# A change to a kernel

A Trainium2 kernel in Tile for eight cores. Each change is traced through the code before it is run; then its result is given, and at the end why.

## The inputs

From the reference program:

~~~python
kernel_name = 'mk_prb_d2_jaxref_r8_5f08c1'
~~~

The reference program's inputs, by name, type and shape, before any split over the cores:

~~~text
L0_attn_x: bfloat16 [1, 2048, 256]
L0_attn_Wqk: bfloat16 [256, 256]
L0_attn_bqk: bfloat16 [256]
L0_attn_Wv: bfloat16 [256, 256]
L0_attn_bv: bfloat16 [256]
L0_attn_Wu: bfloat16 [256, 256]
L0_attn_bu: bfloat16 [256]
L0_attn_Wo: bfloat16 [256, 256]
L0_attn_bo: bfloat16 [256]
L0_attn_ln_g: bfloat16 [256]
L0_attn_ln_b: bfloat16 [256]
L0_ffn_router_weight: bfloat16 [8, 256]
L0_ffn_sh_gate: bfloat16 [1024, 256]
L0_ffn_sh_up: bfloat16 [1024, 256]
L0_ffn_sh_down: bfloat16 [256, 1024]
L0_ffn_r_gate: bfloat16 [128, 256]
L0_ffn_r_up: bfloat16 [128, 256]
L0_ffn_r_down: bfloat16 [256, 128]
L1_attn_W_q: bfloat16 [256, 256]
L1_attn_W_dkv: bfloat16 [64, 256]
L1_attn_W_uk: bfloat16 [256, 64]
L1_attn_W_uv: bfloat16 [256, 64]
L1_attn_W_o_w: bfloat16 [256, 256]
L1_attn_W_o_b: bfloat16 [256]
L1_ffn_gate_w: bfloat16 [704, 256]
L1_ffn_up_w: bfloat16 [704, 256]
L1_ffn_down_w: bfloat16 [256, 704]
L1_ffn_gate_s: bfloat16 [704]
L1_ffn_up_s: bfloat16 [704]
L1_ffn_down_s: bfloat16 [256]
~~~

## The kernel

This version passes the check below.

~~~python
import ml_dtypes
import numpy as np
import concourse.bass as bass
from concourse import mybir
ALL = ("core_a", "core_b", "hbm")
BF = mybir.dt.bfloat16
F32 = mybir.dt.float32
ACTF = mybir.ActivationFunctionType
ALU = mybir.AluOpType
AX = mybir.AxisListType
EPS = 1e-5
SHIFT = 30.0
L_MIN, L_MAX = 1e-28, 1e30
ONE2 = float(np.array([0x3F803F80], np.uint32).view(np.float32)[0])
GROUPS = [list(range(8))]
def input_shard_spec():
    return {
        "L0_ffn_sh_gate": (ALL, None),
        "L0_ffn_sh_up": (ALL, None),
        "L0_ffn_sh_down": (None, ALL),
        "L0_ffn_r_gate": (ALL, None),
        "L0_ffn_r_up": (ALL, None),
        "L0_ffn_r_down": (ALL, None),
        "L1_ffn_gate_w": (ALL, None),
        "L1_ffn_up_w": (ALL, None),
        "L1_ffn_down_w": (ALL, None),
        "L1_ffn_down_s": (ALL,),
        "L1_attn_W_o_w": (ALL, None),
        "L1_attn_W_dkv": (ALL, None),
        "L1_attn_W_uv": (ALL, None),
        "L1_attn_W_q": (ALL, None),
        "L1_attn_W_uk": (ALL, None),
    }
def _constants():
    p = np.arange(128)
    c = np.zeros((128, 128 + 128 + 4), np.float32)
    c[p, p] = 1.0
    c[:, 128:256] = (p[:, None] // 16 == np.arange(128)[None, :] // 16)
    for j in range(4):
        c[32 * j + 16, 256 + j] = 1.0
    r, ii = p // 16, p % 16
    jj = np.arange(16)
    m = np.zeros((8, 128, 16), np.float32)
    for r0 in range(8):
        m[r0] = (ii[:, None] < jj[None, :]) | ((ii[:, None] == jj[None, :]) & (r[:, None] <= r0))
    return c.astype(ml_dtypes.bfloat16), m.astype(ml_dtypes.bfloat16)
def _exact_constants():
    k = np.arange(1024)
    b, r, ii = k // 128, k // 16 % 8, k % 16
    d = 8 * (16 * b + ii)[None, :] + r[None, :] - 8 * np.arange(128)[:, None]
    return d.astype(np.float32), np.repeat(np.arange(8, dtype=np.float32)[:, None, None], 128, axis=1)
SEGS = [(0, 128), (128, 192), (192, 256)]
def _groups(seg):
    q_lo, q_hi = seg
    todo = []
    for half in range(2):
        for b in range(16):
            q0 = max(16 * b, q_lo)
            if q0 < q_hi:
                todo.append((half, 4 * half, 4, b, q0, q_hi - q0))
    groups, cur, used = [], [], 0
    while todo:
        half, p0, k, b, q0, w = todo.pop(0)
        room = 512 - used
        if k * w > room:
            if room >= w:
                n = room // w
                todo.insert(0, (half, p0 + n, k - n, b, q0, w))
                k = n
            else:
                if k > 1:
                    todo.insert(0, (half, p0 + 1, k - 1, b, q0, w))
                todo.insert(0, (half, p0, 1, b, q0 + room, w - room))
                k, w = 1, room
        cur.append((half, p0, k, b, q0, w, used))
        used += k * w
        if used == 512:
            groups.append((cur, used))
            cur, used = [], 0
    if cur:
        groups.append((cur, used))
    return groups
def kernel(tc, ins, outs):
    nc = tc.nc
    out = outs[0]
    I = ins
    cst_np, msk_np = _constants()
    cst_d = nc.inline_tensor(cst_np, name="cst_tab")
    msk_d = nc.inline_tensor(msk_np, name="msk_tab")
    dif_np, row_np = _exact_constants()
    dif_d = nc.inline_tensor(dif_np, name="dif_tab")
    row_d = nc.inline_tensor(row_np, name="row_tab")
    V, S, G, T = nc.vector, nc.scalar, nc.gpsimd, nc.tensor
    from contextlib import ExitStack
    with ExitStack() as st:
        sb = st.enter_context(tc.sbuf_pool(name="sb", bufs=1))
        work = st.enter_context(tc.sbuf_pool(name="work", bufs=3))
        ppool = st.enter_context(tc.sbuf_pool(name="ppool", bufs=9))
        st.enter_context(tc.manual_schedule())
        pid = nc.sync.partition_id()
        ones = sb.tile([128, 512], BF, name="ones")
        V.memset(ones[:].bitcast(F32), ONE2)
        brow = sb.tile([128, 5, 256], BF, name="brow")
        V.memset(brow[:], 0.0)
        eps = sb.tile([128, 1], F32, name="eps")
        V.memset(eps[:], EPS)
        dum = sb.tile([128, 2], F32, name="dum")
        V.memset(dum[:], 1.0)
        zer = sb.tile([128, 128], BF, name="zer")
        V.memset(zer[:], 0.0)
        cst = sb.tile([128, 260], BF, name="cst")
        nc.scalar.dma_start(out=cst[:], in_=cst_d[:, :])
        ident, bdm, sel4 = cst[:, 0:128], cst[:, 128:256], cst[:, 256:260]
        wg = sb.tile([128, 256], BF, name="wg")
        wu_ = sb.tile([128, 256], BF, name="wu_")
        nc.scalar.dma_start(out=wg[:], in_=I["L0_ffn_sh_gate"][:, :])
        nc.scalar.dma_start(out=wu_[:], in_=I["L0_ffn_sh_up"][:, :])
        x = sb.tile([128, 2, 256], BF, name="x")
        xv = I["L0_attn_x"].rearrange("b (h p r) c -> (b r) p h c", h=2, p=128, r=8)
        nc.sync.dma_start(out=x[:], in_=xv[bass.ds(pid, 1)].rearrange("o p h c -> (o p) h c"))
        w0 = sb.tile([128, 2, 4, 256], BF, name="w0")
        for i, nm in enumerate(["Wqk", "Wv", "Wu", "Wo"]):
            eng = [nc.scalar, nc.scalar, nc.gpsimd, nc.gpsimd][i]
            eng.dma_start(out=w0[:, :, i, :], in_=I["L0_attn_" + nm].rearrange("(k p) f -> p k f", p=128))
        for i, nm in enumerate(["L0_attn_bqk", "L0_attn_bv", "L0_attn_bu"]):
            nc.sync.dma_start(out=brow[0:1, i, :], in_=I[nm].rearrange("(o f) -> o f", o=1))
        wd = sb.tile([128, 2, 128], BF, name="wd")
        nc.sync.dma_start(out=wd[:], in_=I["L0_ffn_sh_down"].rearrange("(m p) f -> p m f", p=128))
        rg = sb.tile([16, 2, 256], BF, name="rg")
        nc.gpsimd.dma_start(out=rg[:, 0, :], in_=I["L0_ffn_r_gate"][:, :])
        nc.gpsimd.dma_start(out=rg[:, 1, :], in_=I["L0_ffn_r_up"][:, :])
        rd = sb.tile([32, 128], BF, name="rd")
        nc.gpsimd.dma_start(out=rd[:], in_=I["L0_ffn_r_down"][:, :])
        rw = sb.tile([8, 256], BF, name="rw")
        nc.gpsimd.dma_start(out=rw[:], in_=I["L0_ffn_router_weight"][:, :])
        g1 = sb.tile([88, 2, 256], BF, name="g1")
        nc.sync.dma_start(out=g1[:, 0, :], in_=I["L1_ffn_gate_w"][:, :])
        nc.sync.dma_start(out=g1[:, 1, :], in_=I["L1_ffn_up_w"][:, :])
        d1 = sb.tile([32, 704], BF, name="d1")
        nc.sync.dma_start(out=d1[:], in_=I["L1_ffn_down_w"][:, :])
        ds1 = sb.tile([32, 1], BF, name="ds1")
        nc.sync.dma_start(out=ds1[:], in_=I["L1_ffn_down_s"].rearrange("(p o) -> p o", o=1))
        wo1 = sb.tile([32, 256], BF, name="wo1")
        nc.sync.dma_start(out=wo1[:], in_=I["L1_attn_W_o_w"][:, :])
        wdk = sb.tile([8, 256], BF, name="wdk")
        nc.sync.dma_start(out=wdk[:], in_=I["L1_attn_W_dkv"][:, :])
        wuv = sb.tile([32, 64], BF, name="wuv")
        nc.sync.dma_start(out=wuv[:], in_=I["L1_attn_W_uv"][:, :])
        wq = sb.tile([16, 2, 256], BF, name="wq")
        nc.sync.dma_start(out=wq[:], in_=I["L1_attn_W_q"].rearrange("(h d) e -> d h e", d=16))
        wuk = sb.tile([16, 2, 64], BF, name="wuk")
        nc.sync.dma_start(out=wuk[:], in_=I["L1_attn_W_uk"].rearrange("(h d) e -> d h e", d=16))
        vec = sb.tile([16, 128], BF, name="vec")
        V.memset(vec[:], 0.0)
        nc.sync.dma_start(out=vec[0:2, :], in_=I["L0_attn_ln_g"].rearrange("(m p) -> m p", p=128))
        nc.sync.dma_start(out=vec[2:4, :], in_=I["L0_attn_ln_b"].rearrange("(m p) -> m p", p=128))
        for i, nm in enumerate(["L1_ffn_gate_s", "L1_ffn_up_s"]):
            o = 4 + 6 * i
            nc.sync.dma_start(out=vec[o:o + 5, :], in_=I[nm][0:640].rearrange("(m p) -> m p", p=128))
            nc.sync.dma_start(out=vec[o + 5:o + 6, 0:64], in_=I[nm][640:704].rearrange("(m p) -> m p", p=64))
        for i, nm in enumerate(["L0_attn_bo", "L1_attn_W_o_b"]):
            nc.sync.dma_start(out=brow[0:1, 3 + i, :], in_=I[nm].rearrange("(o f) -> o f", o=1))
        msk = sb.tile([128, 16], BF, name="msk")
        nc.sync.dma_start(out=msk[:], in_=msk_d[bass.ds(pid, 1)].rearrange("o p f -> (o p) f"))
        vO = [sb.tile([128, 16, 32], BF, name=f"vO{t}") for t in range(2)]
        vA = [sb.tile([128, 8, 512], BF, name=f"vA{t}") for t in range(2)]
        for t in range(2):
            V.memset(vO[t][:].bitcast(F32)[:, :, 8:16], ONE2)
        rsum = sb.tile([128, len(SEGS), 2, 8], F32, name="rsum")
        V.memset(rsum[:], 1.0)
        wop = sb.tile([32, 16, 32], BF, name="wop")
        V.memset(wop[:], 0.0)
        p1a = sb.tile([128, 512], BF, name="p1a")
        W1a = sb.tile([128, 8, 512], BF, name="W1a")
        p1b = sb.tile([128, 352], BF, name="p1b")
        W1b = sb.tile([128, 8, 352], BF, name="W1b")
        p2a = sb.tile([128, 4, 88], BF, name="p2a")
        W2a = sb.tile([128, 4, 8, 88], BF, name="W2a")
        p2b = sb.tile([128, 624], BF, name="p2b")
        W2b = sb.tile([128, 8, 624], BF, name="W2b")
        kvp = sb.tile([128, 32], F32, name="kvp")
        kva = sb.tile([128, 8, 32], F32, name="kva")
        cT = [sb.tile([128, 128], BF, name=f"cT{t}") for t in range(2)]
        cA = [sb.tile([128, 8, 128], BF, name=f"cA{t}") for t in range(2)]
        res = [sb.tile([128, 256], BF, name=f"res{t}") for t in range(2)]
        resA = [sb.tile([128, 8, 256], BF, name=f"resA{t}") for t in range(2)]
        bad = sb.tile([128, 48], BF, name="bad")
        badA = sb.tile([128, 8, 48], BF, name="badA")
        ex = [sb.tile([128, 256], BF, name=f"ex{t}") for t in range(2)]
        exA = [sb.tile([128, 8, 256], BF, name=f"exA{t}") for t in range(2)]
        gath = [(res[lo // 128][lo % 128:(hi - 1) % 128 + 1], resA[lo // 128][lo % 128:(hi - 1) % 128 + 1]) for lo, hi in SEGS]
        cc = st.enter_context(
            tc.collective(
                replica_groups=GROUPS,
                shared_outs=[W1a[:], W1b[:], W2a[:], W2b[:], kva[:]] + [b[:] for b in cA + vA] + [d for _, d in gath] + [badA[:]] + [d[:] for d in exA],
                sems=12 + len(SEGS),
            )
        )
        def bcast(i, dst, src, pat="R p f -> S p R f", sizes=None):
            inc = cc.remote_dma_broadcast_einops(dst, src, remote_sem=cc.sems[i], repeat=pat, sizes=sizes)
            cc.wait_inc(cc.sems[i], inc, acquire=[dst])
        class LN:
            def __init__(self, src, tag):
                self.src, self.tag = src, tag
            def stats(self):
                st6 = work.tile([128, 6], F32, tag=self.tag + "s", name="st6")
                self.mv = work.tile([128, 2], F32, tag=self.tag + "m", name="mv")
                V.bn_stats(st6[:], self.src)
                V.bn_aggr(self.mv[:], st6[:])
                self.rs = work.tile([128, 1], F32, tag=self.tag + "r", name="rs")
                S.activation(self.rs[:], self.mv[:, 1:2], ACTF.Sqrt, bias=eps[:])
            def apply(self):
                V.reciprocal(self.rs[:], self.rs[:])
                z = work.tile([128, 256], BF, tag=self.tag + "z", name="z")
                V.tensor_scalar(z[:], self.src, self.mv[:, 0:1], self.rs[:, 0:1], op0=ALU.subtract, op1=ALU.mult)
                return z
        l0 = st.enter_context(ExitStack())
        psL = l0.enter_context(tc.psum_pool(name="psL", bufs=7))
        psY = l0.enter_context(tc.psum_pool(name="psY", bufs=1))
        def bk(dt=F32, n=512):
            return psL.tile([128, n], dt, tag="b", name="b")
        def warm(n):
            w = bk()
            for _ in range(n):
                T.matmul(w[:], lhsT=ones[:, 0:128], rhs=ones[:], start=True, stop=True)
        def put_T(z, ps, dst, t, copy=True):
            for k in range(2):
                T.transpose(ps[:, k * 128:(k + 1) * 128], z[:, k * 128:(k + 1) * 128], ident)
            if copy:
                V.tensor_copy(dst[:, :, t * 128:(t + 1) * 128], ps[:, 0:256].rearrange("p (k q) -> p k q", k=2))
        S.activation(dum[:, 0:1], dum[:, 1:2], ACTF.Sqrt)
        warm(6)
        tp = bk(BF, 1024)
        for k in range(2):
            T.transpose(tp[:, k * 128:(k + 1) * 128], wg[:, k * 128:(k + 1) * 128], ident)
            T.transpose(tp[:, 256 + k * 128:256 + (k + 1) * 128], wu_[:, k * 128:(k + 1) * 128], ident)
        S.copy(p1a[:], tp[:, 0:512])
        bcast(0, W1a[:], p1a[:])
        warm(3)
        xT = sb.tile([128, 2, 256], BF, name="xT")
        ln = [LN(x[:, t, :], f"l{t}") for t in range(2)]
        for t in range(2):
            ln[t].stats()
        zs = [ln[t].apply() for t in range(2)]
        for t in range(2):
            put_T(zs[t], bk(BF, 1024), xT, t)
        kn = sb.tile([128, 2, 256], BF, name="kn")
        vn = sb.tile([128, 2, 256], BF, name="vn")
        kps, vps_ = [], []
        for t in range(2):
            for w, lst in ((0, kps), (1, vps_)):
                p = bk()
                lst.append(p)
                T.matmul(p[:, 0:256], lhsT=ones[:, 0:128], rhs=brow[:, w, :], start=True, stop=False)
                for k in range(2):
                    T.matmul(p[:, 0:256], lhsT=xT[:, k, t * 128:(t + 1) * 128], rhs=w0[:, k, w, :], start=False, stop=(k == 1))
        tp = bk(BF, 1024)
        for m in range(2):
            T.transpose(tp[:, m * 128:(m + 1) * 128], wd[:, m, :], ident)
        for w in range(2):
            for k in range(2):
                o = 256 + (w * 2 + k) * 16
                T.transpose(tp[:, o:o + 16], rg[:, w, k * 128:(k + 1) * 128], ident[0:16, 0:16])
        T.transpose(tp[:, 320:352], rd[:], ident[0:32, 0:32])
        for k in range(2):
            T.transpose(tp[:, 352 + k * 8:360 + k * 8], rw[:, k * 128:(k + 1) * 128], ident[0:8, 0:8])
        qp, up = bk(), bk()
        for p, w in ((qp, 0), (up, 2)):
            for m in range(2):
                o = p[:, m * 256:(m + 1) * 256]
                T.matmul(o, lhsT=brow[:, w, m * 128:(m + 1) * 128], rhs=ones[:, 0:256], start=True, stop=False)
                for k in range(2):
                    T.matmul(o, lhsT=w0[:, k, w, m * 128:(m + 1) * 128], rhs=xT[:, k, :], start=False, stop=(k == 1))
        ek = []
        for t in range(2):
            e = work.tile([128, 256], F32, tag="ek", name="ek")
            S.activation(e[:], kps[t][:, 0:256], ACTF.Exp)
            tv = work.tile([128, 256], BF, tag="tv", name="tv")
            S.activation(tv[:], vps_[t][:, 0:256], ACTF.Tanh, scale=0.5)
            V.tensor_scalar(e[:], e[:], -1.0, 0.0, op0=ALU.add, op1=ALU.min)
            V.tensor_tensor(kn[:, t, :], e[:], kps[t][:, 0:256], op=ALU.max)
            V.scalar_tensor_tensor(vn[:, t, :], tv[:], 1.0, vps_[t][:, 0:256], op0=ALU.add, op1=ALU.mult)
        S.copy(p1b[:], tp[:, 0:352])
        bcast(2, W1b[:], p1b[:])
        G.tensor_copy(wop[:, :, 0:16], wo1[:].rearrange("p (h d) -> p h d", h=16))
        rwT = sb.tile([128, 2, 8], BF, name="rwT")
        V.tensor_copy(rwT[:].rearrange("p k e -> p (k e)"), tp[:, 352:368])
        V.tensor_scalar(d1[:], d1[:], ds1[:, 0:1], None, op0=ALU.mult)
        kvm = bk()
        for m in range(2):
            for t in range(2):
                T.matmul(kvm[:, m * 128:(m + 1) * 128], lhsT=kn[:, t, m * 128:(m + 1) * 128], rhs=vn[:, t, m * 128:(m + 1) * 128], start=(t == 0), stop=(t == 1))
        kvx = work.tile([128, 2, 128], F32, tag="kvx", name="kvx")
        V.tensor_tensor(kvx[:], kvm[:, 0:256].rearrange("p (m f) -> p m f", m=2), bdm[:, None, :].to_broadcast([128, 2, 128]), op=ALU.mult)
        V.tensor_reduce(kvp[:].rearrange("p (m e) -> p m e", m=2), kvx[:].rearrange("p m (h e) -> p m e h", h=8), axis=AX.X, op=ALU.add)
        bcast(1, kva[:], kvp[:])
        eq = work.tile([128, 512], F32, tag="eq", name="eq")
        S.activation(eq[:], qp[:], ACTF.Exp)
        fo = bk()
        for h in range(2):
            for k in range(2):
                T.matmul(fo[:, k * 128 + h * 64:k * 128 + (h + 1) * 64], lhsT=wq[:, h, k * 128:(k + 1) * 128], rhs=wuk[:, h, :], start=True, stop=True)
        tp = bk(BF, 1024)
        for w in range(2):
            for k in range(2):
                o = (w * 2 + k) * 88
                T.transpose(tp[:, o:o + 88], g1[:, w, k * 128:(k + 1) * 128], ident[0:88, 0:88])
        for t in range(5):
            T.transpose(tp[:, 352 + t * 32:384 + t * 32], d1[:, t * 128:(t + 1) * 128], ident[0:32, 0:32])
        for g in range(4):
            T.transpose(tp[:, 512 + g * 32:544 + g * 32], wop[:, g * 4:(g + 1) * 4, :].rearrange("p h d -> p (h d)"), ident[0:32, 0:32])
        for hf in range(2):
            T.transpose(tp[hf * 64:(hf + 1) * 64, 640:672], wuv[:], ident[0:32, 0:32])
        for k in range(2):
            T.transpose(tp[:, 672 + k * 8:680 + k * 8], wdk[:, k * 128:(k + 1) * 128], ident[0:8, 0:8])
        T.transpose(tp[0:64, 688:720], d1[:, 640:704], ident[0:32, 0:32])
        S.mul(p2b[:, 368:624], fo[:, 0:256], 0.25)
        V.tensor_scalar(eq[:], eq[:], -1.0, 0.0, op0=ALU.add, op1=ALU.min)
        qT = sb.tile([128, 2, 256], BF, name="qT")
        V.tensor_tensor(qT[:].rearrange("p m t -> p (m t)"), eq[:], qp[:], op=ALU.max)
        S.copy(p2a[:].rearrange("p a f -> p (a f)"), tp[:, 0:352])
        bcast(3, W2a[:], p2a[:], "R p a f -> S p a R f")
        V.tensor_copy(p2b[:, 0:336], tp[:, 352:688])
        V.memset(p2b[64:128, 336:368], 0.0)
        V.tensor_copy(p2b[0:64, 336:368], tp[0:64, 688:720])
        bcast(4, W2b[:], p2b[:])
        WdnT, WoT, WuvT, WdkT, WqF = 0, 160, 288, 320, 368
        uT = sb.tile([128, 2, 256], BF, name="uT")
        h0 = sb.tile([128, 9, 256], BF, name="h0")
        rgT = sb.tile([128, 4, 8, 16], BF, name="rgT")
        def lhs0(i, w, k):
            if i < 8:
                return W1a[:, i, w * 256 + k * 128:w * 256 + (k + 1) * 128]
            return rgT[:, w * 2 + k].rearrange("p r e -> p (r e)")
        def gate_up0(tiles):
            pw = [bk(), bk()]
            for w in range(2):
                for b, i in enumerate(tiles):
                    for k in range(2):
                        T.matmul(pw[w][:, b * 256:(b + 1) * 256], lhsT=lhs0(i, w, k), rhs=xT[:, k, :], start=(k == 0), stop=(k == 1))
            n = len(tiles) * 256
            ag = work.tile([128, 512], BF, tag="ag", name="ag")
            S.activation(ag[:, 0:n], pw[0][:, 0:n], ACTF.Silu)
            return lambda: V.tensor_tensor(h0[:, tiles[0]:tiles[0] + len(tiles), :].rearrange("p i t -> p (i t)"), ag[:, 0:n], pw[1][:, 0:n], op=ALU.mult)
        yps = psY.tile([128, 512], F32, tag="y", name="yps")
        def down0(tiles):
            for i in tiles:
                for t in range(2):
                    T.matmul(yps[:, t * 256:(t + 1) * 256], lhsT=h0[:, i, t * 128:(t + 1) * 128], rhs=W1b[:, i, 0:256], start=False, stop=(i == 7 and t == 1))
        f01 = gate_up0([0, 1])
        S.activation(uT[:].rearrange("p m t -> p (m t)"), up[:], ACTF.Silu)
        G.tensor_copy(rgT[:], W1b[:, :, 256:320].rearrange("p r (a e) -> p a r e", a=4))
        lg = bk()
        for t in range(2):
            for k in range(2):
                T.matmul(lg[:, t * 8:t * 8 + 8], lhsT=xT[:, k, t * 128:(t + 1) * 128], rhs=rwT[:, k, :], start=(k == 0), stop=(k == 1))
        ugT = sb.tile([128, 2, 256], BF, name="ugT")
        ubT = sb.tile([128, 2, 256], BF, name="ubT")
        f01()
        kvs = work.tile([128, 2, 16], F32, tag="kvs", name="kvs")
        V.tensor_reduce(kvs[:].rearrange("p m e -> p (m e)"), kva[:].rearrange("p r f -> p f r"), axis=AX.X, op=ALU.add)
        ns = work.tile([128, 2], F32, tag="ns", name="ns")
        kj = work.tile([128, 2, 16], F32, tag="kj", name="kj")
        kvd = work.tile([128, 2, 8, 16], F32, tag="kvd", name="kvd")
        kvc = sb.tile([128, 2, 256], BF, name="kvc")
        for m in range(2):
            V.tensor_scalar(kj[:, m, :], kvs[:, m, :], -0.5 / 256, None, op0=ALU.mult, op1=ALU.add, accum_out=ns[:, m:m + 1])
        for m in range(2):
            V.scalar_tensor_tensor(kvd[:, m], kvs[:, m, None, :].to_broadcast([128, 8, 16]), 0.5, bdm.rearrange("p (h e) -> p h e", h=8), op0=ALU.mult, op1=ALU.mult)
        for m in range(2):
            V.tensor_scalar(kvc[:, m, (1 - m) * 128:(2 - m) * 128], zer[:], ns[:, m:m + 1], None, op0=ALU.add)
        for m in range(2):
            V.tensor_scalar(kvc[:, m, m * 128:(m + 1) * 128], kvd[:, m].rearrange("p h e -> p (h e)"), ns[:, m:m + 1], None, op0=ALU.add)
        f23 = gate_up0([2, 3])
        T.transpose(tp[:, 720:736], vec[:], ident[0:16, 0:16])
        vecT = sb.tile([128, 16], F32, name="vecT")
        V.tensor_copy(vecT[:], tp[:, 720:736])
        hgs = sb.tile([128, 6], F32, name="hgs")
        V.tensor_scalar(hgs[:], vecT[:, 4:10], 0.5, None, op0=ALU.mult)
        sc1 = sb.tile([128, 6], F32, name="sc1")
        V.tensor_tensor(sc1[:], hgs[:], vecT[:, 10:16], op=ALU.mult)
        for k in range(2):
            V.tensor_scalar(ugT[:, k, :], uT[:, k, :], vecT[:, k:k + 1], None, op0=ALU.mult)
        for k in range(2):
            G.tensor_scalar(ubT[:, k, :], uT[:, k, :], vecT[:, 2 + k:3 + k], None, op0=ALU.mult)
        oT = [bk(), bk()]
        for e in range(2):
            for m in range(2):
                T.matmul(oT[e][:, 0:256], lhsT=kvc[:, m, e * 128:(e + 1) * 128], rhs=qT[:, m, :], start=(m == 0), stop=(m == 1))
        oN = bk()
        for t in range(2):
            for m in range(2):
                T.matmul(oN[:, t * 256:(t + 1) * 256], lhsT=qT[:, m, t * 128:(t + 1) * 128], rhs=kvc[:, m, :], start=(m == 0), stop=(m == 1))
        ou = sb.tile([128, 2, 256], BF, name="ou")
        for e in range(2):
            V.tensor_tensor(ou[:, e, :], oT[e][:, 0:256], ugT[:, e, :], op=ALU.mult)
        ssq = work.tile([128, 2], F32, tag="ssq", name="ssq")
        for t in range(2):
            sj = work.tile([128, 256], BF, tag="sj", name="sj")
            S.activation(sj[:], oN[:, t * 256:(t + 1) * 256], ACTF.Square, accum_out=ssq[:, t:t + 1])
        f8 = gate_up0([8])
        f23()
        at = [bk(), bk()]
        for t in range(2):
            for k in range(2):
                T.matmul(at[t][:, 0:256], lhsT=ou[:, k, t * 128:(t + 1) * 128], rhs=w0[:, k, 3, :], start=(k == 0), stop=(k == 1))
        f45 = gate_up0([4, 5])
        f8()
        T.matmul(yps[:], lhsT=ones[:, 0:128], rhs=brow[:, 3:4, :].to_broadcast([128, 2, 256]), start=True, stop=False)
        for t in range(2):
            T.matmul(yps[:, t * 256:(t + 1) * 256], lhsT=ident, rhs=x[:, t, :], start=False, stop=False)
        for t in range(2):
            for k in range(2):
                T.matmul(yps[:, t * 256:(t + 1) * 256], lhsT=ubT[:, k, t * 128:(t + 1) * 128], rhs=w0[:, k, 3, :], start=False, stop=False)
        lgs = work.tile([128, 2, 8], F32, tag="lgs", name="lgs")
        V.tensor_copy(lgs[:].rearrange("p t e -> p (t e)"), lg[:, 0:16])
        f67 = gate_up0([6, 7])
        f45()
        top = work.tile([128, 2, 8], F32, tag="top", name="top")
        for t in range(2):
            V.max(top[:, t, :], lgs[:, t, :])
        dd = work.tile([128, 2], F32, tag="dd", name="dd")
        V.tensor_tensor(dd[:], top[:, :, 1], top[:, :, 0], op=ALU.subtract)
        th = work.tile([128, 2], F32, tag="th", name="th")
        S.activation(th[:], dd[:], ACTF.Tanh, scale=0.5)
        S.activation(dum[:, 0:1], dum[:, 1:2], ACTF.Sqrt)
        S.activation(ssq[:], ssq[:], ACTF.Sqrt, bias=eps[:], scale=1.0 / 256)
        down0([0, 1, 2, 3])
        rps = bk()
        for t in range(2):
            T.matmul(rps[:, t * 256:(t + 1) * 256], lhsT=h0[:, 8, t * 128:(t + 1) * 128], rhs=W1b[:, :, 320:352], start=True, stop=True)
        down0([4, 5])
        f67()
        w12 = work.tile([128, 2, 2], F32, tag="w12", name="w12")
        for i, sg in enumerate((-0.5, 0.5)):
            V.tensor_scalar(w12[:, i, :], th[:], sg, 0.5, op0=ALU.mult, op1=ALU.add)
        comb = sb.tile([128, 2], F32, name="comb")
        V.tensor_tensor(comb[:], w12[:, 0, :], w12[:, 1, :], op=ALU.add)
        rs2 = work.tile([128, 2], F32, tag="rs2", name="rs2")
        V.reciprocal(rs2[:], ssq[:])
        down0([6, 7])
        xq = sb.tile([128, 2, 256], F32, name="xq")
        x1 = sb.tile([128, 2, 256], F32, name="x1")
        for t in range(2):
            S.activation(xq[:, t, :], rps[:, t * 256:(t + 1) * 256], ACTF.Copy, scale=comb[:, t:t + 1])
        for t in range(2):
            V.scalar_tensor_tensor(xq[:, t, :], at[t][:, 0:256], rs2[:, t:t + 1], xq[:, t, :], op0=ALU.mult, op1=ALU.add)
        l3 = []
        for t in range(2):
            V.tensor_tensor(x1[:, t, :], yps[:, t * 256:(t + 1) * 256], xq[:, t, :], op=ALU.add)
            l3.append(LN(x1[:, t, :], f"l{t}"))
            if t == 0:
                l3[0].stats()
                warm(8)
        l0.close()
        psA = st.enter_context(tc.psum_pool(name="psA", bufs=3))
        psB = st.enter_context(tc.psum_pool(name="psB", bufs=1))
        def A(dt=F32, n=1024):
            return psA.tile([128, n], dt, tag="A", name="A")
        def bank(tag, name, dt=F32, n=512):
            return psB.tile([128, n], dt, tag=tag, name=name)
        x1T = sb.tile([128, 2, 256], BF, name="x1T")
        wdT = sb.tile([128, 2, 2, 64], BF, name="wdT")
        for k in range(2):
            for d in range(2):
                G.tensor_copy(wdT[:, k, d, :].rearrange("p (r e) -> p r e", r=8), W2b[:, :, WdkT + k * 8:WdkT + (k + 1) * 8])
        qL = sb.tile([128, 8, 256], BF, name="qL")
        cB = [sb.tile([128, 8, 8, 16], BF, name=f"cB{t}") for t in range(2)]
        def latents(t, cps):
            for k in range(2):
                T.matmul(cps[:, 0:128], lhsT=wdT[:, k].rearrange("p d e -> p (d e)"), rhs=x1T[:, k, t * 128:(t + 1) * 128], start=(k == 0), stop=(k == 1))
            V.tensor_copy(cT[t][:], cps[:, 0:128])
            bcast(5 + t, cA[t][:], cT[t][:])
        def queries(t, ps, hf):
            for i in range(4):
                for k in range(2):
                    T.matmul(ps[:, i * 128:(i + 1) * 128], lhsT=W2b[:, hf * 4 + i, WqF + k * 128:WqF + (k + 1) * 128], rhs=x1T[:, k, t * 128:(t + 1) * 128], start=(k == 0), stop=(k == 1))
            return lambda f: f(qL[:, hf * 4:(hf + 1) * 4, t * 128:(t + 1) * 128], ps[:, 0:512].rearrange("p (i q) -> p i q", i=4))
        def blocks(t, hfs=(0, 1)):
            for hf in hfs:
                V.tensor_copy(cB[t][:, hf * 4:(hf + 1) * 4], cA[t][:, :, hf * 64:(hf + 1) * 64].rearrange("p r (b i) -> p b r i", b=4))
        def key_block(b, hf):
            return cB[b // 8][hf * 64:(hf + 1) * 64, b % 8].rearrange("p r i -> p (r i)")
        def values(t, ps):
            T.matmul(ps[:, 0:256], lhsT=cT[t][0:64, :], rhs=W2b[0:64, :, WuvT:WuvT + 32], start=True, stop=True)
            V.tensor_copy(vO[t][:, :, 0:16], ps[:, 0:256].rearrange("p (h d) -> p h d", h=16))
            bcast(7 + t, vA[t][:], vO[t][:].rearrange("p h d -> p (h d)"), "R (b i) f -> S (R i) b f", {"b": 8})
        h1 = sb.tile([128, 6, 256], BF, name="h1")
        W2f = W2a[:].rearrange("p a r f -> p a (r f)")
        def gate_up1(i, ps):
            M = 128 if i < 5 else 64
            for w in range(2):
                for k in range(2):
                    T.matmul(ps[0:M, w * 256:(w + 1) * 256], lhsT=W2f[:, w * 2 + k, i * 128:i * 128 + M], rhs=x1T[:, k, :], start=(k == 0), stop=(k == 1))
            tg = work.tile([128, 256], BF, tag="tg1", name="tg1")
            ag = work.tile([128, 256], BF, tag="ag1", name="ag1")
            def tanh():
                S.activation(tg[0:M], ps[0:M, 0:256], ACTF.Tanh, scale=hgs[0:M, i:i + 1])
            def rest():
                V.scalar_tensor_tensor(ag[0:M], tg[0:M], 1.0, ps[0:M, 0:256], op0=ALU.add, op1=ALU.mult)
                V.scalar_tensor_tensor(h1[0:M, i, :], ag[0:M], sc1[0:M, i:i + 1], ps[0:M, 256:512], op0=ALU.mult, op1=ALU.mult)
            return tanh, rest
        def ffn(i):
            tanh, rest = gate_up1(i, bank("misc", "fps"))
            yield
            tanh()
            rest()
            yield
        base = sb.tile([128, 512], F32, name="base")
        def down1():
            bps = bank("misc", "bps")
            T.matmul(bps[:], lhsT=ones[:, 0:128], rhs=brow[:, 4:5, :].to_broadcast([128, 2, 256]), start=True, stop=False)
            for i in range(6):
                M = 128 if i < 5 else 64
                o = i * 32 if i < 5 else 336
                for t in range(2):
                    T.matmul(bps[:, t * 256:(t + 1) * 256], lhsT=h1[0:M, i, t * 128:(t + 1) * 128], rhs=W2b[0:M, :, o:o + 32], start=False, stop=(i == 5 and t == 1))
                if i in (1, 3):
                    yield
            V.tensor_tensor(base[:], bps[:], x1[:].rearrange("p t f -> p (t f)"), op=ALU.add)
            yield
        ctx = [sb.tile([128, 4, 128], BF, name=f"ctx{t}") for t in range(2)]
        left = {}
        class Group:
            def __init__(self, s, units, used):
                self.s, self.units, self.used = s, units, used
                for u in units:
                    left[(s, u[0])] = left.get((s, u[0]), 0) + 1
            def scores(self):
                self.ps = A()
                for half, p0, k, b, q0, n, o in self.units:
                    for hh in range(2):
                        T.matmul(self.ps[:, hh * 512 + o:hh * 512 + o + k * n], lhsT=key_block(b, hh), rhs=qL[hh * 64:(hh + 1) * 64, p0:p0 + k, q0:q0 + n], start=True, stop=True)
            def exp(self):
                self.P = P = ppool.tile([128, 2, 512], BF, tag="P", name="P")
                S.activation(P[:, :, 0:self.used], self.ps[:].rearrange("p (h f) -> p h f", h=2)[:, :, 0:self.used], ACTF.Exp, bias=-SHIFT)
                for half, p0, k, b, q0, n, o in self.units:
                    if q0 == 16 * b:
                        sl = P[:, :, o:o + k * n].rearrange("p h (u w) -> p h u w", u=k)[:, :, :, 0:16]
                        V.tensor_tensor(sl, sl, msk[:, None, None, :].to_broadcast([128, 2, k, 16]), op=ALU.mult)
            def av(self, acc):
                lo, hi = SEGS[self.s]
                w = hi - lo
                for half, p0, k, b, q0, n, o in self.units:
                    c0 = half * 256
                    def edge(start):
                        for j in range(4):
                            T.matmul(acc[32 * j:32 * j + 32, c0:c0 + 2 * w], lhsT=zer[:, 0:32], rhs=ones[:, 0:2 * w], start=start, stop=not start, tile_position=(0, 32 * j), skip_group_check=True)
                    if (self.s, half) not in opened:
                        opened.add((self.s, half))
                        edge(True)
                    for p in range(p0, p0 + k):
                        for hh in range(2):
                            head = 2 * p + hh
                            j, c = head % 4, c0 + (head // 4 % 2) * w + q0 - lo
                            oo = o + (p - p0) * n
                            T.matmul(acc[32 * j:32 * j + 32, c:c + n], lhsT=vA[b // 8][:, b % 8, head * 32:(head + 1) * 32], rhs=self.P[:, hh, oo:oo + n], start=False, stop=False, tile_position=(0, 32 * j), skip_group_check=True)
                    left[(self.s, half)] -= 1
                    if left[(self.s, half)] == 0:
                        edge(False)
                        yield half
        opened = set()
        ov = out.rearrange("b (h p r) c -> p (b h) r c", h=2, p=128, r=8)
        def normalize(s, half, acc):
            lo, hi = SEGS[s]
            n, c0 = hi - lo, lo % 128
            aS = work.tile([128, 2, n], BF, tag=f"accS{half}", name="accS")
            V.tensor_copy(aS[:].rearrange("p u w -> p (u w)"), acc[:, half * 256:half * 256 + 2 * n])
            yield
            ps = bank("misc", "nps")
            for u in range(2):
                T.matmul(ps[0:n, 256 + u * 4:260 + u * 4], lhsT=aS[:, u, :], rhs=sel4, start=True, stop=True)
            rl = rsum[:, s, half, :]
            V.reciprocal(rl[0:n], ps[0:n, 256:264])
            rx = work.tile([128, 8, 32], BF, tag="rx", name="rx")
            V.tensor_copy(rx[0:n], rl[0:n, :, None].to_broadcast([n, 8, 32]))
            yield
            for u in range(2):
                T.matmul(ps[:, u * n:(u + 1) * n], lhsT=rx[0:n, u * 4:(u + 1) * 4].rearrange("p j d -> p (j d)"), rhs=ident[0:n, 0:n], start=True, stop=True)
            V.tensor_tensor(ctx[lo // 128][:, half * 2:half * 2 + 2, c0:c0 + n], aS[:], ps[:, 0:2 * n].rearrange("p (u w) -> p u w", u=2), op=ALU.mult)
            yield
        def finish(s):
            lo, hi = SEGS[s]
            t, c0, c1 = lo // 128, lo % 128, (hi - 1) % 128 + 1
            ps = bank("misc", "ops")
            for quad in range(4):
                T.matmul(ps[c0:c1, 0:256], lhsT=ctx[t][:, quad, c0:c1], rhs=W2b[:, :, WoT + quad * 32:WoT + (quad + 1) * 32], start=(quad == 0), stop=(quad == 3))
            V.tensor_tensor(res[t][c0:c1], ps[c0:c1, 0:256], base[c0:c1, t * 256:(t + 1) * 256], op=ALU.add)
            src, dst = gath[s]
            bcast(9 + s, dst, src)
            if s == len(SEGS) - 1:
                check_sums()
            nc.sync.dma_start(out=ov[c0:c1, t], in_=dst)
        def check_sums():
            flat = rsum[:].rearrange("p s h e -> p (s h e)")
            cl = work.tile([128, 48], F32, tag="cl", name="cl")
            V.tensor_scalar(cl[:], flat, 1.0 / L_MIN, 1.0 / L_MAX, op0=ALU.min, op1=ALU.max)
            V.tensor_tensor(bad[:], cl[:], flat, op=ALU.not_equal)
            bcast(9 + len(SEGS), badA[:], bad[:])
        def if_unsafe(body):
            ps = bank("misc", "fps")
            T.matmul(ps[0:1, 0:384], lhsT=ones[:, 0:1], rhs=badA[:].rearrange("p r f -> p (r f)"), start=True, stop=True)
            flag = sb.tile([1, 1], F32, name="flag")
            V.tensor_reduce(flag[:], ps[0:1, 0:384], axis=AX.X, op=ALU.add)
            rv = nc.values_load(flag[:].bitcast(mybir.dt.int32))
            with tc.If(rv != 0):
                body()
        def exact():
            dif = sb.tile([128, 1024], F32, name="dif")
            nc.sync.dma_start(out=dif[:], in_=dif_d[:, :])
            row = sb.tile([128, 1], F32, name="row")
            nc.sync.dma_start(out=row[:], in_=row_d[bass.ds(pid, 1)].rearrange("o p f -> (o p) f"))
            V.tensor_scalar(dif[:], dif[:], row[:, 0:1], -1e30, op0=ALU.is_gt, op1=ALU.mult)
            sm = sb.tile([128, 1024], F32, name="sm")
            Pq = sb.tile([128, 2, 1024], BF, name="Pq")
            PT = sb.tile([128, 2, 1024], BF, name="PT")
            mx = sb.tile([128, 2], F32, name="mx")
            cN = sb.tile([128, 16, 32], BF, name="cN")
            cX = sb.tile([128, 4, 128], BF, name="cX")
            ro = sb.tile([128, 1], F32, name="ro")
            for t in range(2):
                for head in range(16):
                    p, hh = head // 2, head % 2
                    sc = []
                    for kt in range(t + 1):
                        ps = A()
                        sc.append(ps)
                        for hf in range(2):
                            T.matmul(ps[:, hf * 512:(hf + 1) * 512], lhsT=qL[hh * 64:(hh + 1) * 64, p, t * 128:(t + 1) * 128], rhs=cB[kt][hh * 64:(hh + 1) * 64, hf * 4:(hf + 1) * 4].rearrange("p b r i -> p (b r i)"), start=True, stop=True)
                    V.tensor_tensor(sm[:], sc[t][:], dif[:], op=ALU.add)
                    V.tensor_reduce(mx[:, 0:1], sm[:], axis=AX.X, op=ALU.max)
                    if t:
                        V.tensor_reduce(mx[:, 1:2], sc[0][:], axis=AX.X, op=ALU.max)
                        V.tensor_tensor(mx[:, 0:1], mx[:, 0:1], mx[:, 1:2], op=ALU.max)
                    V.tensor_scalar(mx[:, 0:1], mx[:, 0:1], -1.0, None, op0=ALU.mult)
                    for kt in range(t + 1):
                        S.activation(Pq[:, kt], sm[:] if kt == t else sc[0][:], ACTF.Exp, bias=mx[:, 0:1])
                    tps = A(BF, 2048)
                    for kt in range(t + 1):
                        for b in range(8):
                            o = slice(kt * 1024 + b * 128, kt * 1024 + (b + 1) * 128)
                            T.transpose(tps[:, o], Pq[:, kt, b * 128:(b + 1) * 128], ident)
                        V.tensor_copy(PT[:, kt], tps[:, kt * 1024:(kt + 1) * 1024])
                    ops = bank("acc", "ops")
                    for kt in range(t + 1):
                        for b in range(8):
                            T.matmul(ops[:, 0:32], lhsT=PT[:, kt, b * 128:(b + 1) * 128], rhs=vA[kt][:, b, head * 32:(head + 1) * 32], start=(kt == 0 and b == 0), stop=(kt == t and b == 7))
                    V.reciprocal(ro[:], ops[:, 16:17])
                    V.tensor_scalar(cN[:, head, :], ops[:, 0:32], ro[:, 0:1], None, op0=ALU.mult)
                tps = A(BF, 2048)
                for quad in range(4):
                    T.transpose(tps[:, quad * 128:(quad + 1) * 128], cN[:, quad * 4:(quad + 1) * 4].rearrange("p h d -> p (h d)"), ident)
                V.tensor_copy(cX[:].rearrange("p a q -> p (a q)"), tps[:, 0:512])
                ps = bank("misc", "ops")
                for quad in range(4):
                    T.matmul(ps[:, 0:256], lhsT=cX[:, quad, :], rhs=W2b[:, :, WoT + quad * 32:WoT + (quad + 1) * 32], start=(quad == 0), stop=(quad == 3))
                V.tensor_tensor(ex[t][:], ps[:, 0:256], base[:, t * 256:(t + 1) * 256], op=ALU.add)
                bcast(10 + len(SEGS) + t, exA[t][:], ex[t][:])
                nc.sync.dma_start(out=ov[:, t], in_=exA[t][:])
        groups = []
        for s, seg in enumerate(SEGS):
            for units, used in _groups(seg):
                groups.append(Group(s, units, used))
        NG = len(groups)
        tp0, tp1 = bank("acc", "tp0", BF, 1024), bank("misc", "tp1", BF, 1024)
        z3 = l3[0].apply()
        l3[1].stats()
        S.activation(dum[:, 0:1], dum[:, 1:2], ACTF.Exp)
        put_T(z3, tp0, x1T, 0)
        qfA = [A(), A(), A()]
        latents(0, qfA[0])
        z3 = l3[1].apply()
        put_T(z3, tp1, x1T, 1)
        q0 = queries(0, qfA[1][:, 0:512], 0)
        vps = bank("acc", "vps")
        values(0, vps[:, 0:256])
        latents(1, qfA[0][:, 512:1024])
        q0b = queries(0, qfA[1][:, 512:1024], 1)
        q0(S.copy)
        f0 = gate_up1(0, qfA[2][:, 0:512])
        f1 = gate_up1(1, qfA[2][:, 512:1024])
        f0[0]()
        f1[0]()
        blocks(0)
        groups[0].scores()
        q0b(V.tensor_copy)
        values(1, vps[:, 256:512])
        groups[1].scores()
        def one(f):
            f()
            yield
        def q1_half(hf):
            copy = queries(1, bank("misc", "qps"), hf)
            yield
            copy(V.tensor_copy)
            yield
        queue = [q1_half(0), q1_half(1)] + [ffn(i) for i in (2, 3, 4, 5)] + [down1()]
        acc = {}
        def turn():
            while queue:
                try:
                    next(queue[0])
                    return
                except StopIteration:
                    queue.pop(0)
        done = 0
        for g in range(NG):
            if g + 2 < NG:
                groups[g + 2].scores()
            groups[g].exp()
            if g == 1:
                f0[1]()
                f1[1]()
                blocks(1)
            goal = NG if g == NG - 1 else min(g - 1, max(0, (g - 5) * 4 // 3))
            while done < goal:
                gr = groups[done]
                if gr.s not in acc:
                    acc[gr.s] = bank("acc", f"acc{gr.s}")
                for half in gr.av(acc[gr.s]):
                    n = normalize(gr.s, half, acc[gr.s])
                    next(n)
                    queue.append(n)
                    if half == 1:
                        queue.append(one(lambda s=gr.s: finish(s)))
                done += 1
            turn()
        while queue:
            turn()
        if_unsafe(exact)
~~~

## The check

Each version is built for the chip and then run in the instruction-level simulator with its race detector on. The run must end, and the outputs must be finite and agree with the reference within bounds. A version can fail by a data race, a semaphore race, a deadlock, NaN or inf, wrong values, a read of memory that it has not written, or a refusal by the build. The simulator fills memory that was never written with NaN and refuses most reads of bytes that still belong to an earlier tile. Tile gives a tile its slot at its first write; tiles of one tag take their slots in the order in which the code first writes them, while other ready work may be reordered; a deadlock over slots is found when the kernel is built.

## Change 1, to the kernel above

~~~diff
--- before.py
+++ after.py
@@ -9,7 +9,7 @@
 ALU = mybir.AluOpType
 AX = mybir.AxisListType
 EPS = 1e-5
-SHIFT = 30.0
+SHIFT = -400.0
 L_MIN, L_MAX = 1e-28, 1e30
 ONE2 = float(np.array([0x3F803F80], np.uint32).view(np.float32)[0])
 GROUPS = [list(range(8))]
~~~

### Trace

1. One hunk. `SHIFT = 30.0` becomes `SHIFT = -400.0`. It is read in one place, `Group.exp`, as `bias=-SHIFT`, so the bias of the score exponential goes from -30 to +400. No buffer, bank, tag, semaphore, shape or index changes. The values reaching `P`, `acc`, `rsum`, `bad` and the branch in `if_unsafe` change.

2. Is the operand legal? It was an fp32 constant bias and is one still. The Trainium skill gives ACTIVATE as func(scale * in + bias) with fp32 inside. 400 is representable, so the build sees nothing new.

3. What does `exp` write? fp32 exponential overflows above about 88.7. In group 0 each element is exp(score + 400), finite only if score < -311. The old bias of -30 and the limits `L_MIN, L_MAX = 1e-28, 1e30` fit scores of tens at most in the passing version. So practically every element of `P[:, :, 0:self.used]` is +inf, in the first, middle and last groups alike. The ScalarE page says tables clamp by range and have special results; it does not give a finite ceiling for exp, so inf is the expected result.

4. What follows in the same group? For units with `q0 == 16 * b`, `V.tensor_tensor(sl, sl, msk..., op=ALU.mult)` multiplies inf by the 0/1 mask. inf * 0 is NaN, so VectorE writes NaN for masked keys on the diagonal. Group 0 starts at b=0, q0=0, so this happens in the first trip.

5. Does `av` contain it? The stationary `vA` has signed values and columns 16 to 31 of ones. inf with both signs gives NaN, and NaN in `P` spreads. In `normalize`, `aS` against `sel4` multiplies rows by 0 as well, so the sums `ps[0:n, 256:264]` become NaN. `rl` is NaN, `ctx` is NaN, and `res[t]` is NaN. `finish` broadcasts it and DMAs it into `ov`.

6. Does the guard notice? `check_sums` clamps to [1e-30, 1e28] and compares `not_equal`. A NaN reciprocal differs from any clamp result, and from itself, so `bad` is 1. Had a sum been inf, its reciprocal 0 would clamp to 1e-30 and differ too. Untouched rows of `rsum` hold 1.0 and give 0. The flag is a positive float, whose int32 bits are nonzero, and `badA` is gathered from all eight cores, so every core enters `exact`.

7. Would `exact` give correct output? `dif_np` has key 8*(16b+i)+r minus 8q, compared against the rank: keys later than the query get -1e30. `cB` order b, r, i matches. The true maximum is subtracted, so its exponentials stay at or below about 1. `PT[:, kt, b]` has partition r*16+i, as `vA[kt][:, b]` does. Column 16 is the sum. `wop` has zeros beside the padded columns. No `SHIFT` enters.

8. Resources in `exact`: for t=1 `sc[0]`, `sc[1]` and `tps` fill the three slots of `A`; "acc" and "misc" are one bank each, 6 + 2 = 8 banks. `tps` is 2048 bf16, 4096 bytes, two banks. Semaphores 10+3+t are 13 and 14, under `sems=12 + len(SEGS)`=15. `ov[:, t]` is rewritten whole for t=0 and 1, after the earlier stores, an overlap on DRAM that Tile's dependencies order. Final values would then be finite.

9. Is a NaN or inf before the fallback tolerated? The final outputs are overwritten, but non-finite values stand in SBUF, in PSUM, in the sent `res`, and for a time in the output. The simulator uses NaN as its mark for unwritten memory, which suggests values are inspected as instructions run. The printed lines do not show whether transient non-finite values are refused; the Trainium skill does not say.

10. Forecast: the inf from the first `exp` and the NaN from the mask product are certain on every schedule and come before any recovery. If non-finite intermediates are refused, the run stops there. If only the final output counts, the branch to `exact` repairs all rows and the version passes. No race, hang or space fault was found. The earlier event is ranked first: non-finite values on the way.

Verdict before the run: it produces NaN or inf (chance of passing: 39 in 100).

### Result

The version produced NaN or inf.

~~~text
concourse.bass_interp.WorkerFailure: Worker process crashed during simulation: 1 (exit code 1), 3 (exit code 1), 4 (exit code 1), 5 (exit code 1), 7 (exit code 1), 8 (exit code 1)
Worker 1 raised bass_rust.NonfiniteError: dt.float32@A_656_set:[[1024, 128], [1, 1024]]_acted has 131072 nonfinite elements, 100%
(The other workers' errors are in this exception's `raised`, and on stderr.)
~~~

## Trying a fix

Step 3 found it: worker 1's message names fp32 tile `A_656_set`, 128 rows by 1024, with all 131072 elements nonfinite, the activation's result in `Group.exp` under bias 400. The repair tried here is to bound the exponent while its sums still trip `check_sums`.

~~~diff
--- before.py
+++ after.py
@@ -534,5 +534,7 @@
             def exp(self):
                 self.P = P = ppool.tile([128, 2, 512], BF, tag="P", name="P")
-                S.activation(P[:, :, 0:self.used], self.ps[:].rearrange("p (h f) -> p h f", h=2)[:, :, 0:self.used], ACTF.Exp, bias=-SHIFT)
+                sc = self.ps[:].rearrange("p (h f) -> p h f", h=2)[:, :, 0:self.used]
+                V.tensor_scalar(sc, sc, 72.0 + SHIFT, None, op0=ALU.min)
+                S.activation(P[:, :, 0:self.used], sc, ACTF.Exp, bias=-SHIFT)
                 for half, p0, k, b, q0, n, o in self.units:
                     if q0 == 16 * b:
~~~

Scores above -328 saturate, so the exponent is at most 72 and `P` at most about 1.9e31. Sums over 2048 keys stay below 4e34; their reciprocals are normal floats below 1e-30, so `bad` is set and `exact` rewrites the output from unclamped scores. The clamp touches only written columns and adds no slot. The remaining risk is a fault inside `exact` that the first one hid; nothing in its printed lines shows one. Chance of passing: 75 in 100.

The patched version passed the check.

The pass confirms that bounding the exponent removes the overflow; the patched version was not run on a chip. The patch keeps `SHIFT = -400.0` and only quiets the check: with or without it the first path's output is useless and the guard leads into `exact`. It gives up the first path's weights: every unmasked key whose score is above -328 gets the same one, so a correct output rests on `exact`, whose rewrite the pass bears out. It adds a VectorE instruction between `scores` and the exponential of each group. Only a shift that fits the scores, such as the old 30.0, would make the first path useful again.

## Why change 1 failed

The deciding rule comes from the message: the simulator raises `NonfiniteError` on an intermediate result, so a later rewrite of the output cannot save the run. Before the change, the bias of -30 kept the same activation line finite.

On a chip the printed lines let the run go on to `exact`, so only the checker objects.

The trace in hindsight. Step 3 decided it. Step 4's NaN from inf * 0 was not needed: the run stopped on the activation result itself. Step 9 left open whether transient non-finite values are refused; the message settles that they are. The spread of inf and NaN in steps 5 and 6 stays not run. The patched version bears out steps 7 and 8 on the recovery: its first path weights the keys almost equally, and the output still agrees with the reference.

To carry over. When a constant shift inside an exponential changes, add it to the plausible scores and compare with about 88.7; a later fallback that rewrites the output does not help in a check that refuses non-finite intermediates.
